# A change to a kernel

A Trainium2 kernel in raw Bass. Each change is traced through the code before it is run; then its result is given, and at the end why.

## The inputs

From the reference program:

~~~python
kernel_name = 'mk_flamingo_gated_d1_seqx_r4_825e32'
~~~

The reference program's inputs, by name, type and shape:

~~~text
x: float32 [4, 512, 512]
ctx_1024: float32 [4, 512, 256]
g_xattn: float32 [1]
g_ffn: float32 [1]
L0_xattn_Wq: float32 [128, 256]
L0_xattn_bq: float32 [128]
L0_xattn_Wk: float32 [128, 256]
L0_xattn_bk: float32 [128]
L0_ffn_W_up: float32 [2048, 512]
L0_ffn_W_gate: float32 [2048, 512]
L0_ffn_W_down: float32 [512, 2048]
~~~

## The kernel

This version passes the check below.

~~~python
from contextlib import ExitStack
import concourse.bass as bass
from concourse import mybir
def gated_block_kernel(nc, x, xT, ctxT, wqkT, bqk, gates, wugT, wdT, out):
    F32, F16, BF16 = mybir.dt.float32, mybir.dt.float16, mybir.dt.bfloat16
    ALU, ACT, AX = mybir.AluOpType, mybir.ActivationFunctionType, mybir.AxisListType
    ds = bass.ds
    P = 128
    NB, ROWS, DM = x.shape
    NC = ctxT.shape[2]
    KD = DM // P
    NT = ROWS // P
    NE = wdT.shape[1]
    WCOLS = NE * KD * P
    NABS = 4
    ACOLS = WCOLS // NABS
    TCH = WCOLS // (2 * NT)
    LN_EPS, Q_EPS = 1e-5, 1e-8
    XS = 2.0 ** 10
    HS = 2.0 ** -3
    assert (NB, NT, KD, NE) == (4, 4, 4, 16) and DM * XS * XS < 65504.0 ** 2 and DM * DM * HS < 65504.0
    stack = ExitStack()
    with stack:
        def sb(name, shape, dt=F32):
            return stack.enter_context(nc.sbuf_tensor(name, shape, dt))
        def sem(name):
            return stack.enter_context(nc.semaphore(name))
        x_sb = sb("x_sb", [P, NB * NT * DM])
        xt_sb = sb("xt_sb", [P, NT, KD, P])
        xh = sb("xh", [P, NB * KD * ROWS], F16)
        xl = sb("xl", [P, NB * KD * ROWS], F16)
        w_st = sb("w_st", [P, 2 * WCOLS])
        t_ug = sb("t_ug", [P, 2 * WCOLS], BF16)
        NCTX, NQK, NAT = NC * ROWS, ROWS, KD * ROWS
        shared = sb("shared", [P, NCTX + 2 * NQK + 2 * NAT + 2 * DM])
        o = 0
        ctx_sb = shared[:, o:o + NCTX]; o += NCTX
        q_sb = shared[:, o:o + NQK]; o += NQK
        k_sb = shared[:, o:o + NQK]; o += NQK
        AT0 = o; o += 2 * NAT
        p_sb = [shared[:, o + j * DM:o + (j + 1) * DM] for j in range(2)]
        t_d = shared[:, 0:WCOLS // 2].bitcast(BF16)
        o = AT0 + NAT
        a_sb = [shared[:, o + j * ROWS:o + (j + 1) * ROWS] for j in range(2)]; o += 2 * ROWS
        h_sb = [shared[:, o + j * ROWS:o + (j + 1) * ROWS] for j in range(2)]; o += 2 * ROWS
        hh = [shared[:, o + j * ROWS // 2:o + (j + 1) * ROWS // 2].bitcast(F16) for j in range(2)]; o += ROWS
        hl = [shared[:, o + j * ROWS // 2:o + (j + 1) * ROWS // 2].bitcast(F16) for j in range(2)]; o += ROWS
        x2n = [sb(f"x2n{j}", [P, DM]) for j in range(2)]
        below = sb("below", [P, TCH], BF16)
        wqk = sb("wqk", [P, NC, 2, P])
        bqk_sb = sb("bqk_sb", [P, 2])
        gate_sb = sb("gate_sb", [P, 2])
        tanh_sb = sb("tanh_sb", [P, 2])
        warm = sb("warm", [P, 2])
        ident = sb("ident", [P, P])
        mhalf = sb("mhalf", [P, 1])
        mone = sb("mone", [P, 1])
        nmax = sb("nmax", [P, NT])
        zsum = sb("zsum", [P, NT])
        rz = sb("rz", [P, NT])
        st1, mv1 = sb("st1", [P, NT, 6]), sb("mv1", [P, NT, 2])
        st2, mv2 = sb("st2", [P, NT, 6]), sb("mv2", [P, NT, 2])
        ve1, r1, tr1, km1 = (sb(n, [P, NT]) for n in ("ve1", "r1", "tr1", "km1"))
        ve2, r2 = sb("ve2", [P, NT]), sb("r2", [P, NT])
        wabs_all = sb("wabs", [P, 3 * 2 * NT])
        wabs = wabs_all[:, :].rearrange("p (m c) -> p m c", m=3)
        wabs_gate = wabs[:, 1, :]
        wred = sb("wred", [P, 3, 8])
        scale = sb("scale", [P, 3])
        thr = sb("thr", [P, 3])
        nthr = sb("nthr", [P, 3])
        su = sb("su", [P, 1])
        kap0, kap = sb("kap0", [P, 1]), sb("kap", [P, 1])
        c0, c1, c_out = sb("c0", [P, 1]), sb("c1", [P, 1]), sb("c_out", [P, 1])
        bank = [stack.enter_context(nc.psum_tensor(f"bank{j}", [P, 512], F32)) for j in range(8)]
        ps_q, ps_k = bank[0], bank[1]
        ps_e = bank[2:4]
        ps_x = bank[4:6]
        ps_pt, ps_x2t = bank[6], bank[7]
        ps_up, ps_gate = [bank[0], bank[2]], [bank[1], bank[3]]
        ps_o = bank[4:8]
        d_qk, d_gate, d_ctx, d_x, d_out = (sem(n) for n in ("d_qk", "d_gate", "d_ctx", "d_x", "d_out"))
        d_xt = [sem(f"d_xt{i}") for i in range(NT)]
        d_w = [[sem(f"d_w{m}{c}") for c in range(NABS)] for m in range(3)]
        s_id, s_const, s_tanh, s_abs, s_red, s_thr, s_coef = (
            sem(n) for n in ("s_id", "s_const", "s_tanh", "s_abs", "s_red", "s_thr", "s_coef"))
        s_proj, s_e, s_pt, s_xm, s_x2t = (sem(n) for n in ("s_proj", "s_e", "s_pt", "s_xm", "s_x2t"))
        s_qk, s_exp, s_at, s_y, s_xh = (sem(n) for n in ("s_qk", "s_exp", "s_at", "s_y", "s_xh"))
        s_max, s_rz, s_pn, s_bs, s_ln1, s_x1, s_ln2, s_x2n, s_xl = (
            sem(n) for n in ("s_max", "s_rz", "s_pn", "s_bs", "s_ln1", "s_x1", "s_ln2", "s_x2n", "s_xl"))
        s_below, s_below_d, s_tug, s_td = (sem(n) for n in ("s_below", "s_below_d", "s_tug", "s_td"))
        s_pool, s_r1, s_r2 = sem("s_pool"), sem("s_r1"), sem("s_r2")
        s_up, s_gt, s_dn, s_bank = (sem(n) for n in ("s_up", "s_gt", "s_dn", "s_bank"))
        s_a, s_hh, s_h, s_hl, s_out = (sem(n) for n in ("s_a", "s_hh", "s_h", "s_hl", "s_out"))
        def x_tile(b, i):
            return x_sb[:, ds(b * (NT * DM) + i * DM, DM)]
        def at_batch(b):
            return shared[:, ds((b % 2) * NAT + AT0, NAT)].rearrange("p (k m) -> p k m", k=KD)
        def ln_batch(t, b):
            return t[:, ds(b * (KD * ROWS), KD * ROWS)].rearrange("p (k t) -> p k t", k=KD)
        def begins(b, i):
            return isinstance(b, int) and b == 0 and i >= 2
        def e_bank(b, i):
            return (ps_x if begins(b, i) else ps_e)[i % 2][:, :]
        def p_rows(b, i):
            return shared[:, AT0 + NAT + (i % 2) * DM:AT0 + NAT + (i % 2 + 1) * DM] if begins(b, i) else p_sb[i % 2]
        def hold(eng, s, value):
            eng.wait_ge(s, value)
            eng.nop(nofuse=True)
        block = stack.enter_context(nc.Block())
        @block.sync
        def _(sp):
            sp.dma_start(wqk[:, :, :, :], wqkT).then_inc(d_qk, 16)
            sp.dma_start(bqk_sb[:, :], bqk).then_inc(d_qk, 16)
            def load_ctx(b):
                sp.dma_start(ctx_sb, ctxT[ds(b, 1)].rearrange("b p c r -> p (b c r)")).then_inc(d_ctx, 16)
            def load_xt(b, i):
                sp.dma_start(xt_sb[:, i, :, :],
                             xT[ds(b, 1), i].rearrange("b p k t -> p (b k) t")).then_inc(d_xt[i], 16)
            load_ctx(0)
            sp.dma_start(gate_sb[:, :], gates).then_inc(d_gate, 16)
            for i in range(NT):
                load_xt(0, i)
            for c in range(NABS):
                if c == 1:
                    sp.wait_ge(s_proj, 2)
                    load_ctx(1)
                sp.dma_start(w_st[:, c * ACOLS:(c + 1) * ACOLS],
                             wugT[0][:, c * ACOLS:(c + 1) * ACOLS]).then_inc(d_w[0][c], 16)
            for c in range(NABS):
                sp.dma_start(w_st[:, WCOLS + c * ACOLS:WCOLS + (c + 1) * ACOLS],
                             wugT[1][:, c * ACOLS:(c + 1) * ACOLS]).then_inc(d_w[1][c], 16)
            with sp.Fori(0, NB - 2) as b:
                sp.wait_ge(s_proj, b * 2 + 4)
                load_ctx(b + 2)
                for i in range(NT):
                    sp.wait_ge(s_xm, b * NT + i + 1)
                    load_xt(b + 1, i)
            def load_down(c):
                sp.wait_ge(s_tug, 2 * c + 2)
                sp.dma_start(w_st[:, c * ACOLS:(c + 1) * ACOLS],
                             wdT.rearrange("p e n -> p (e n)")[:, c * ACOLS:(c + 1) * ACOLS]).then_inc(d_w[2][c], 16)
            load_down(0)
            load_down(1)
            for i in range(NT):
                sp.wait_ge(s_xm, (NB - 2) * NT + i + 1)
                load_xt(NB - 1, i)
                if i == 2:
                    load_down(2)
            load_down(3)
            with sp.Fori(0, NB) as b:
                for j in range(NT):
                    sp.wait_ge(s_out, b * NT + j + 1)
                    sp.dma_start(out[ds(b, 1), j * P:(j + 1) * P, :].rearrange("b p n -> p (b n)"),
                                 x_tile(b, j)).then_inc(d_out, 16)
            sp.wait_ge(d_out, 16 * NB * NT)
        @block.gpsimd
        def _(pool):
            def load_x(b):
                if b > 0:
                    pool.wait_ge(d_x, 16 * b)
                pool.dma_start(x_sb[:, b * NT * DM:(b + 1) * NT * DM].rearrange("p (i n) -> p i n", i=NT),
                               x[b].rearrange("(i p) n -> p i n", p=P)).then_inc(d_x, 16)
            pool.memset(ident[:, :], 0.0).then_inc(s_id, 1)
            pool.memset(mhalf[:, :], -0.5).then_inc(s_const, 1)
            pool.memset(mone[:, :], -1.0).then_inc(s_const, 1)
            pool.wait_ge(s_id, 1)
            pool.affine_select(out=ident[:, :], in_=ident[:, :], compare_op=ALU.not_equal, fill=1.0, base=0,
                               pattern=[[-1, P]], channel_multiplier=1).then_inc(s_id, 1)
            pool.wait_ge(d_qk, 32)
            load_x(0)
            reds = [0]
            def red(ins):
                reds[0] += 1
                ins.then_inc(s_red, 1)
                pool.wait_ge(s_red, reds[0])
            def weight_scale(m):
                pool.wait_ge(s_abs, (NABS, NABS + 2 * NT, 2 * NABS + 2 * NT)[m])
                if m == 1:
                    red(pool.tensor_tensor(wred[:, m, 0:4], wabs[:, m, 0:4], wabs[:, m, 4:8], ALU.add))
                four = wred[:, m, 0:4] if m == 1 else wabs[:, m, 0:4]
                red(pool.tensor_tensor(wred[:, m, 4:6], four[:, 0:2], four[:, 2:4], ALU.add))
                red(pool.tensor_tensor(wred[:, m, 6:7], wred[:, m, 4:5], wred[:, m, 5:6], ALU.add))
                red(pool.partition_all_reduce(wred[:, m, 7:8], wred[:, m, 6:7], P, bass.bass_isa.ReduceOp.add))
                red(pool.tensor_scalar(scale[:, m:m + 1], wred[:, m, 7:8], 1.0 / (P * WCOLS), Q_EPS, ALU.mult, ALU.add))
                red(pool.tensor_scalar(thr[:, m:m + 1], scale[:, m:m + 1], 0.5, 0.0, ALU.mult, ALU.add))
                pool.tensor_scalar(nthr[:, m:m + 1], scale[:, m:m + 1], -0.5, 0.0, ALU.mult, ALU.add).then_inc(s_thr, 1)
            def rstd1(b, i):
                n = 3 * i if isinstance(b, int) and b == 0 and i < 2 else (b * NT + i) * 5 - 2
                hold(pool, s_ln1, b * NT + i + 1)
                pool.tensor_scalar(ve1[:, i:i + 1], mv1[:, i, 1:2], LN_EPS, 1.0, ALU.add, ALU.mult).then_inc(s_pool, 1)
                hold(pool, s_pool, n + 1)
                pool.tensor_tensor(r1[:, i:i + 1], ve1[:, i:i + 1], mhalf[:, :], ALU.pow).then_inc(s_pool, 1)
                hold(pool, s_pool, n + 2)
                pool.tensor_tensor(tr1[:, i:i + 1], r1[:, i:i + 1], tanh_sb[:, 0:1], ALU.mult).then_inc(s_pool, 1)
                hold(pool, s_pool, n + 3)
                pool.tensor_scalar(km1[:, i:i + 1], mv1[:, i, 0:1], tr1[:, i:i + 1], -1.0, ALU.mult, ALU.mult)\
                    .then_inc(s_r1, 1)
            def rstd2(b, i, final=False):
                n = (b * NT + i) * 5 + 6 - (3 if final else 0)
                hold(pool, s_ln2, b * NT + i + 1)
                pool.tensor_scalar(ve2[:, i:i + 1], mv2[:, i, 1:2], LN_EPS, XS ** -2, ALU.add, ALU.mult)\
                    .then_inc(s_pool, 1)
                hold(pool, s_pool, n + 1)
                pool.tensor_tensor(r2[:, i:i + 1], ve2[:, i:i + 1], mhalf[:, :], ALU.pow).then_inc(s_pool, 1)
                hold(pool, s_pool, n + 2)
                pool.nop().then_inc(s_r2, 1)
            pool.wait_ge(s_tanh, 1)
            pool.wait_ge(s_const, 2)
            rstd1(0, 0)
            rstd1(0, 1)
            load_x(1)
            def attention(b, first=False, last=False):
                for i in range(NT):
                    rstd2(b, i, final=last and i == NT - 1)
                    if i + 2 < NT:
                        rstd1(b, i + 2)
                    elif not last:
                        rstd1(b + 1, i + 2 - NT)
                    if first and i == 1:
                        load_x(2)
                    if last and i == 0:
                        weight_scale(1)
                if first:
                    load_x(3)
                    weight_scale(0)
                    red(pool.tensor_scalar(kap0[:, :], scale[:, 0:1], XS / HS, 0.0, ALU.mult, ALU.add))
                    red(pool.tensor_tensor(kap[:, :], kap0[:, :], mone[:, :], ALU.pow))
                    pool.tensor_scalar(su[:, :], scale[:, 0:1], 1.0 / XS, 0.0, ALU.mult, ALU.add).then_inc(s_coef, 1)
                if last:
                    weight_scale(2)
            attention(0, first=True)
            with pool.Fori(1, NB - 1) as b:
                attention(b)
            attention(NB - 1, last=True)
            red(pool.tensor_tensor(c0[:, :], scale[:, 0:1], scale[:, 1:2], ALU.mult))
            red(pool.tensor_scalar(c1[:, :], scale[:, 2:3], c0[:, :], 1.0 / HS, ALU.mult, ALU.mult))
            pool.tensor_tensor(c_out[:, :], c1[:, :], tanh_sb[:, 1:2], ALU.mult).then_inc(s_coef, 1)
        @block.tensor
        def _(pe):
            def project(b, m):
                if m == 0:
                    pe.wait_ge(d_ctx, (b + 1) * 16)
                for c in range(NC):
                    last = pe.matmul((ps_q, ps_k)[m][:, :], wqk[:, c, m, :], ctx_sb[:, c * ROWS:(c + 1) * ROWS],
                                     start=(c == 0), stop=(c == NC - 1))
                last.then_inc(s_proj, 1)
            def energy(b, i):
                if i == 0:
                    pe.wait_ge(s_qk, b * 2 + 2)
                if i >= 2 and not begins(b, i):
                    pe.wait_ge(s_exp, b * NT + i - 1)
                pe.matmul(e_bank(b, i), q_sb[:, i * P:(i + 1) * P], k_sb, start=True, stop=True).then_inc(s_e, 1)
            def transpose_p(b, i):
                pe.wait_ge(s_pn, b * NT + i + 1)
                pe.wait_ge(s_at, b * NT + i)
                for k in range(KD):
                    last = pe.transpose(ps_pt[:, k * P:(k + 1) * P], p_rows(b, i)[:, k * P:(k + 1) * P], ident[:, :])
                last.then_inc(s_pt, 1)
            def mix(b, i):
                if i == 0:
                    pe.wait_ge(s_at, b * NT + NT)
                pe.wait_ge(d_xt[i], (b + 1) * 16)
                if not (isinstance(b, int) and b * NT + i < 2):
                    pe.wait_ge(s_x1, b * NT + i - 1)
                at = at_batch(b)
                for k in range(KD):
                    last = pe.matmul(ps_x[i % 2][:, :], xt_sb[:, i, k, :], at[:, k, :],
                                     start=(k == 0), stop=(k == KD - 1))
                last.then_inc(s_xm, 1)
            def transpose_x(g, i):
                pe.wait_ge(s_x2n, g + 1)
                pe.wait_ge(s_xl, g)
                for k in range(KD):
                    last = pe.transpose(ps_x2t[:, k * P:(k + 1) * P], x2n[i % 2][:, k * P:(k + 1) * P], ident[:, :])
                last.then_inc(s_x2t, 1)
            pe.wait_ge(d_qk, 32)
            pe.wait_ge(s_id, 2)
            project(0, 0)
            project(0, 1)
            for i in range(NT):
                energy(0, i)
            for i in range(NT - 1):
                if i == NT - 2:
                    project(1, 0)
                transpose_p(0, i)
            def attention(b, first=False, last=False):
                if not (first or last):
                    project(b + 1, 0)
                if not (first or last):
                    transpose_x(b * NT - 2, NT - 2)
                transpose_p(b, NT - 1)
                if not last:
                    project(b + 1, 1)
                for i in range(NT):
                    if not last and i == NT - 1:
                        transpose_p(b + 1, NT - 2)
                    mix(b, i)
                    if last:
                        transpose_x(b * NT + i - 2, (i - 2) % NT)
                    if not last:
                        if i == 0:
                            energy(b + 1, 0)
                            energy(b + 1, 1)
                        elif i < NT - 1:
                            transpose_p(b + 1, i - 1)
                        if i in (1, 2):
                            energy(b + 1, i + 1)
                    if not last and not (first and i == 0) and i < NT - 1:
                        transpose_x(b * NT + i - 1, i - 1)
            attention(0, first=True)
            with pe.Fori(1, NB - 1) as b:
                attention(b)
            attention(NB - 1, last=True)
            def up_gate(b, e, par, free=True, head=False, between=None):
                if free:
                    pe.wait_ge(s_h, b * NE + e - 1)
                hi, lo = ln_batch(xh, b), ln_batch(xl, b)
                for m, (ps, done) in enumerate(((ps_up, s_up), (ps_gate, s_gt))):
                    if head and m == 1:
                        pe.wait_ge(s_tug, e + (WCOLS // TCH + 1))
                    for k in range(KD):
                        w = t_ug[:, ds(e * (KD * P) + (m * WCOLS + k * P), P)]
                        pe.matmul(ps[par][:, :], w, hi[:, k, :], start=(k == 0), stop=False)
                        last = pe.matmul(ps[par][:, :], w, lo[:, k, :], start=False, stop=(k == KD - 1))
                    last.then_inc(done, 1)
                    if m == 0 and between:
                        between()
            def down(b, e, par, first=False, last=False, head=False):
                if head:
                    pe.wait_ge(s_td, e + 1)
                pe.wait_ge(s_hl, b * NE + e + 1)
                w = t_d[:, ds(e * DM, DM)]
                for j in range(NT):
                    if first and not head:
                        pe.wait_ge(s_out, b * NT + j - (NT - 1))
                    pe.matmul(ps_o[j][:, :], hh[par][:, j * P:(j + 1) * P], w, start=first, stop=False)
                    ins = pe.matmul(ps_o[j][:, :], hl[par][:, j * P:(j + 1) * P], w, start=False, stop=last)
                    if last:
                        ins.then_inc(s_bank, 1)
                    elif j == NT - 1:
                        ins.then_inc(s_dn, 1)
            def ffn(b, head=False, tail=False):
                up_gate(b, 1, 1, free=not head, head=head,
                        between=(lambda: transpose_x(NB * NT - 1, NT - 1)) if head else None)
                down(b, 0, 0, first=True, head=head)
                with pe.Fori(1, NE // 2) as r:
                    up_gate(b, r * 2, 0, head=head)
                    down(b, r * 2 - 1, 1, head=head)
                    up_gate(b, r * 2 + 1, 1, head=head)
                    down(b, r * 2, 0, head=head)
                if not tail:
                    up_gate(b + 1, 0, 0)
                down(b, NE - 1, 1, last=True, head=head)
            up_gate(0, 0, 0, free=False, head=True)
            transpose_x(NB * NT - 2, NT - 2)
            ffn(0, head=True)
            with pe.Fori(1, NB - 1) as b:
                ffn(b)
            ffn(NB - 1, tail=True)
        @block.scalar
        def _(act):
            def sum_abs(m, c):
                act.wait_ge(d_w[m][c], 16)
                cols = slice(c * ACOLS, (c + 1) * ACOLS)
                junk = (t_d if m == 2 else t_ug)[:, cols]
                act.activation(junk, w_st[:, cols], ACT.Abs, accum_out=wabs[:, m, c:c + 1]).then_inc(s_abs, 1)
            def sum_abs_gate(chunk):
                cols = ds(chunk * TCH + WCOLS, TCH)
                act.activation(t_ug[:, cols], w_st[:, cols], ACT.Abs,
                               accum_out=wabs_gate[:, ds(chunk, 1)]).then_inc(s_abs, 1)
            def bias_qk(b, m):
                if m == 0 and not (isinstance(b, int) and b == 0):
                    act.wait_ge(s_e, b * NT)
                act.wait_ge(s_proj, b * 2 + m + 1)
                act.activation((q_sb, k_sb)[m], (ps_q, ps_k)[m][:, :], ACT.Identity,
                               bias=bqk_sb[:, m:m + 1]).then_inc(s_qk, 1)
            def exp_row(b, i):
                if not (isinstance(b, int) and b == 0):
                    act.wait_ge(s_pt, b * NT + i - 1)
                act.wait_ge(s_max, b * NT + i + 1)
                act.activation(p_rows(b, i), e_bank(b, i), ACT.Exp, bias=nmax[:, i:i + 1],
                               accum_out=zsum[:, i:i + 1]).then_inc(s_exp, 1)
            def norm_p(b, i):
                act.wait_ge(s_rz, b * NT + i + 1)
                act.activation(p_rows(b, i), p_rows(b, i), ACT.Copy, scale=rz[:, i:i + 1]).then_inc(s_pn, 1)
            def copy_at(b, i):
                act.wait_ge(s_pt, b * NT + i + 1)
                act.activation(at_batch(b)[:, :, i * P:(i + 1) * P],
                               ps_pt[:, :].rearrange("p (k m) -> p k m", k=KD), ACT.Copy).then_inc(s_at, 1)
            def shift_x(b, i):
                act.wait_ge(s_r1, b * NT + i + 1)
                act.activation(x_tile(b, i), x_tile(b, i), ACT.Identity, bias=km1[:, i:i + 1]).then_inc(s_y, 1)
            def high_x(b, i, g):
                act.wait_ge(s_x2t, g + 1)
                act.activation(ln_batch(xh, b)[:, :, i * P:(i + 1) * P],
                               ps_x2t[:, :].rearrange("p (k t) -> p k t", k=KD), ACT.Copy).then_inc(s_xh, 1)
            act.wait_ge(d_gate, 16)
            act.activation(tanh_sb[:, :], gate_sb[:, :], ACT.Tanh).then_inc(s_tanh, 1)
            act.wait_ge(d_qk, 32)
            bias_qk(0, 0)
            bias_qk(0, 1)
            for i in range(NT):
                exp_row(0, i)
                if i > 0:
                    norm_p(0, i - 1)
            copy_at(0, 0)
            norm_p(0, NT - 1)
            for i in range(1, NT - 1):
                copy_at(0, i)
            def attention(b, first=False, last=False):
                if not last:
                    bias_qk(b + 1, 0)
                if not (first or last):
                    high_x(b - 1, NT - 2, b * NT - 2)
                copy_at(b, NT - 1)
                shift_x(b, 0)
                if last:
                    act.activation(warm[:, :], tanh_sb[:, :], ACT.Silu)
                else:
                    bias_qk(b + 1, 1)
                if first:
                    sum_abs(0, 0)
                    sum_abs(0, 1)
                elif not last:
                    sum_abs_gate(b * NT - NT)
                    sum_abs_gate(b * NT + (1 - NT))
                for i in range(NT):
                    if not last and i == NT - 1:
                        copy_at(b + 1, NT - 2)
                        norm_p(b + 1, NT - 1)
                    if last:
                        high_x(b if i > 1 else b - 1, (i - 2) % NT, b * NT + i - 2)
                    elif i == 0:
                        exp_row(b + 1, 0)
                        exp_row(b + 1, 1)
                        if not first:
                            high_x(b - 1, NT - 1, b * NT - 1)
                        norm_p(b + 1, 0)
                        norm_p(b + 1, 1)
                    elif i < NT - 1:
                        copy_at(b + 1, i - 1)
                        exp_row(b + 1, i + 1)
                        high_x(b, i - 1, b * NT + i - 1)
                        if i == 1:
                            norm_p(b + 1, 2)
                    if i < NT - 1:
                        shift_x(b, i + 1)
                    if first and i in (0, 3):
                        sum_abs(0, 2 + (i > 0))
                    elif first:
                        pass
                    elif last:
                        sum_abs(2, i)
                    elif i < 2:
                        sum_abs_gate(b * NT + (i + 2 - NT))
            attention(0, first=True)
            for c in range(NABS):
                act.wait_ge(d_w[1][c], 16)
            with act.Fori(1, NB - 1) as b:
                attention(b)
            attention(NB - 1, last=True)
            high_x(NB - 1, NT - 2, NB * NT - 2)
            def silu(b, e, par, head=False):
                act.wait_ge(s_up, b * NE + e + 1)
                if not head:
                    act.wait_ge(s_h, b * NE + e - 1)
                act.activation(a_sb[par], ps_up[par][:, :], ACT.Silu, scale=su[:, :]).then_inc(s_a, 1)
            def high_h(b, e, par, head=False):
                act.wait_ge(s_h, b * NE + e + 1)
                if isinstance(e, int) and e == 1 and not head:
                    act.wait_ge(s_bank, b * NT)
                elif isinstance(e, int) and e == 0 and not head:
                    act.wait_ge(s_dn, b * (NE - 1))
                elif not isinstance(e, int):
                    act.wait_ge(s_dn, b * (NE - 1) + e - 1)
                act.activation(hh[par], h_sb[par], ACT.Copy).then_inc(s_hh, 1)
            def ffn(b, head=False):
                for e in range(2):
                    silu(b, e, e, head)
                    if head and e == 0:
                        high_x(NB - 1, NT - 1, NB * NT - 1)
                    high_h(b, e, e, head)
                with act.Fori(1, NE // 2) as r:
                    for e in range(2):
                        silu(b, r * 2 + e, e)
                        high_h(b, r * 2 + e, e)
            act.wait_ge(s_coef, 1)
            ffn(0, head=True)
            with act.Fori(1, NB) as b:
                ffn(b)
        @block.vector
        def _(dve):
            def row_max(b, i):
                dve.wait_ge(s_e, b * NT + i + 1)
                dve.tensor_reduce(nmax[:, i:i + 1], e_bank(b, i), AX.X, ALU.max, negate=True).then_inc(s_max, 1)
            def row_rsum(b, i):
                hold(dve, s_exp, b * NT + i + 1)
                dve.reciprocal(rz[:, i:i + 1], zsum[:, i:i + 1]).then_inc(s_rz, 1)
            def stats1(b, i):
                if i == 0:
                    hold(dve, d_x, (b + 1) * 16)
                dve.bn_stats(st1[:, i, :], x_tile(b, i)).then_inc(s_bs, 1)
            def aggregate1(b, i):
                early = isinstance(b, int) and b == 0 and i < 2
                hold(dve, s_bs, i + 1 if early else (b * NT + i) * 2)
                dve.bn_aggr(mv1[:, i, :], st1[:, i, :]).then_inc(s_ln1, 1)
            def make_x1(b, i):
                dve.wait_ge(s_y, b * NT + i + 1)
                hold(dve, s_xm, b * NT + i + 1)
                dve.scalar_tensor_tensor(x_tile(b, i), ps_x[i % 2][:, :], tr1[:, i:i + 1], x_tile(b, i),
                                         ALU.mult, ALU.add).then_inc(s_x1, 1)
            def stats2(b, i):
                hold(dve, s_x1, b * NT + i + 1)
                dve.bn_stats(st2[:, i, :], x_tile(b, i)).then_inc(s_bs, 1)
            def aggregate2(b, i, n):
                hold(dve, s_bs, n)
                dve.bn_aggr(mv2[:, i, :], st2[:, i, :]).then_inc(s_ln2, 1)
            def norm_x1(b, i):
                if not (isinstance(b, int) and b * NT + i < 2):
                    dve.wait_ge(s_x2t, b * NT + i - 1)
                hold(dve, s_r2, b * NT + i + 1)
                dve.tensor_scalar(x2n[i % 2][:, :], x_tile(b, i), mv2[:, i, 0:1], r2[:, i:i + 1],
                                  ALU.subtract, ALU.mult).then_inc(s_x2n, 1)
            def low_x(b, i, g):
                hold(dve, s_xh, g + 1)
                cols = slice(i * P, (i + 1) * P)
                dve.tensor_tensor(ln_batch(xl, b)[:, :, cols], ps_x2t[:, :].rearrange("p (k t) -> p k t", k=KD),
                                  ln_batch(xh, b)[:, :, cols], ALU.subtract).then_inc(s_xl, 1)
            def is_below(at, n, m, tmp, done):
                dve.tensor_scalar(tmp, w_st[:, ds(at, n)], nthr[:, m:m + 1], None, ALU.is_lt).then_inc(done, 1)
            def is_above_less(dst, at, n, m, tmp, done):
                dve.scalar_tensor_tensor(dst, w_st[:, ds(at, n)], thr[:, m:m + 1], tmp,
                                         ALU.is_gt, ALU.subtract).then_inc(done, 1)
            def up_below(chunk):
                is_below(chunk * TCH, TCH, 0, below[:, :], s_below)
            def up_ternary(chunk):
                hold(dve, s_below, chunk + 1)
                is_above_less(t_ug[:, ds(chunk * TCH, TCH)], chunk * TCH, TCH, 0, below[:, :], s_tug)
            def ternary_gate(e):
                hold(dve, s_tug, e + WCOLS // TCH)
                is_below(e * DM + WCOLS, DM, 1, below[:, 0:DM], s_below)
                hold(dve, s_below, e + WCOLS // TCH + 1)
                is_above_less(t_ug[:, ds(e * DM + WCOLS, DM)], e * DM + WCOLS, DM, 1, below[:, 0:DM], s_tug)
            def ternary_down(e):
                is_below(e * DM, DM, 2, below[:, DM:2 * DM], s_below_d)
                hold(dve, s_below_d, e + 1)
                is_above_less(t_d[:, ds(e * DM, DM)], e * DM, DM, 2, below[:, DM:2 * DM], s_td)
            row_max(0, 0)
            for i in range(NT):
                if i + 1 < NT:
                    row_max(0, i + 1)
                row_rsum(0, i)
            for i in range(2):
                stats1(0, i)
                aggregate1(0, i)
            def attention(b, first=False, last=False):
                for i in range(NT):
                    nb, ni = (b, i + 2) if i + 2 < NT else (b + 1, i + 2 - NT)
                    more = not (last and i + 2 >= NT)
                    if i == 0 and not (first or last):
                        low_x(b - 1, NT - 2, b * NT - 2)
                    make_x1(b, i)
                    if not last and i == 0:
                        row_max(b + 1, 0)
                    if not last and i < NT - 1:
                        row_max(b + 1, i + 1)
                    stats2(b, i)
                    if more:
                        stats1(nb, ni)
                    aggregate2(b, i, NB * NT * 2 if last and i == NT - 1 else (b * NT + i) * 2 + 3)
                    if more:
                        aggregate1(nb, ni)
                    if not last and i == 0:
                        row_rsum(b + 1, 0)
                    if not last and i < NT - 1:
                        row_rsum(b + 1, i + 1)
                    if last:
                        low_x(b if i > 1 else b - 1, (i - 2) % NT, b * NT + i - 2)
                    if not last and 0 < i < NT - 1:
                        low_x(b, i - 1, b * NT + i - 1)
                    if i == 0 and not (first or last):
                        low_x(b - 1, NT - 1, b * NT - 1)
                    if not (first or last):
                        up_below(b * NT + (i - NT))
                    norm_x1(b, i)
                    if not (first or last):
                        up_ternary(b * NT + (i - NT))
                    if last and i in (1, 2):
                        if i == 1:
                            dve.wait_ge(s_thr, 2)
                        ternary_gate(i - 1)
            attention(0, first=True)
            dve.wait_ge(s_thr, 1)
            with dve.Fori(1, NB - 1) as b:
                attention(b)
            attention(NB - 1, last=True)
            low_x(NB - 1, NT - 2, NB * NT - 2)
            def make_h(b, e, par, head=False):
                if not head:
                    dve.wait_ge(s_hh, b * NE + e - 1)
                dve.wait_ge(s_gt, b * NE + e + 1)
                hold(dve, s_a, b * NE + e + 1)
                dve.scalar_tensor_tensor(h_sb[par], a_sb[par], kap[:, :], ps_gate[par][:, :],
                                         ALU.mult, ALU.mult).then_inc(s_h, 1)
            def low_h(b, e, par):
                hold(dve, s_hh, b * NE + e + 1)
                dve.tensor_tensor(hl[par], h_sb[par], hh[par], ALU.subtract).then_inc(s_hl, 1)
            def ffn(b, head=False):
                def pair(e0, end=False):
                    for j in range(2):
                        e = e0 + j
                        make_h(b, e, j, head and isinstance(e0, int) and e0 == 0)
                        if head and isinstance(e, int) and e == 0:
                            low_x(NB - 1, NT - 1, NB * NT - 1)
                        low_h(b, e, j)
                        if head and not (end and j == 1):
                            ternary_down(e + 1)
                        if head and not end:
                            ternary_gate(e + 2)
                pair(0)
                with dve.Fori(1, NE // 2 - 1) as r:
                    pair(r * 2)
                pair(NE - 2, end=True)
                for j in range(NT):
                    hold(dve, s_bank, b * NT + j + 1)
                    if head and j == 0:
                        dve.wait_ge(s_coef, 2)
                    dve.scalar_tensor_tensor(x_tile(b, j), ps_o[j][:, :], c_out[:, :], x_tile(b, j),
                                             ALU.mult, ALU.add).then_inc(s_out, 1)
            dve.wait_ge(s_thr, 3)
            ternary_down(0)
            ffn(0, head=True)
            with dve.Fori(1, NB) as b:
                ffn(b)
def kernel(x, ctx_1024, g_xattn, g_ffn, L0_xattn_Wq, L0_xattn_bq, L0_xattn_Wk, L0_xattn_bk,
           L0_ffn_W_up, L0_ffn_W_gate, L0_ffn_W_down):
    import numpy as np
    import concourse.bacc as bacc
    from concourse.bass_utils import run_bass_kernel_spmd
    P = 128
    f = np.ascontiguousarray
    x, ctx = np.asarray(x), np.asarray(ctx_1024)
    NB, T, D = x.shape
    C = ctx.shape[2]
    E = L0_ffn_W_up.shape[0]
    def in_chunks(w):
        return np.asarray(w).reshape(E // P, P, D // P, P).transpose(3, 0, 2, 1).reshape(P, -1)
    wqk = np.stack([np.asarray(L0_xattn_Wq).T, np.asarray(L0_xattn_Wk).T], 1)
    arrays = {
        "x": f(x),
        "xT": f(x.reshape(NB, T // P, P, D // P, P).transpose(0, 1, 4, 3, 2)),
        "ctxT": f(ctx.reshape(NB, T, C // P, P).transpose(0, 3, 2, 1)),
        "wqkT": f(wqk.reshape(C // P, P, 2, P).transpose(1, 0, 2, 3)),
        "bqk": f(np.stack([np.asarray(L0_xattn_bq), np.asarray(L0_xattn_bk)], 1)),
        "gates": f(np.broadcast_to(np.stack([np.asarray(g_xattn)[0], np.asarray(g_ffn)[0]])[None, :], (P, 2))),
        "wugT": f(np.stack([in_chunks(L0_ffn_W_up), in_chunks(L0_ffn_W_gate)])),
        "wdT": f(np.asarray(L0_ffn_W_down).T.reshape(E // P, P, D).transpose(1, 0, 2)),
    }
    nc = bacc.Bacc("TRN2", target_bir_lowering=False, num_devices=1)
    aps = [nc.dram_tensor(f"in_{n}", a.shape, mybir.dt.from_np(a.dtype), kind="ExternalInput").ap()
           for n, a in arrays.items()]
    out = nc.dram_tensor("out", (NB, T, D), mybir.dt.float32, kind="ExternalOutput").ap()
    gated_block_kernel(nc, *aps, out)
    r = run_bass_kernel_spmd(nc, [{f"in_{n}": a for n, a in arrays.items()}], core_ids=[0])
    return r.results[0]["out"]
~~~

## The check

Each version is built for the chip and then run in the instruction-level simulator with its race detector on. The run must end, and the outputs must be finite and agree with the reference within bounds. A version can fail by a data race, a semaphore race, a deadlock, NaN or inf, wrong values, a read of memory that it has not written, or a refusal by the build. The simulator fills memory that was never written with NaN and refuses most reads of bytes that still belong to an earlier tile.

## Change 1, to the kernel above

~~~diff
--- before.py
+++ after.py
@@ -211,6 +211,8 @@
             rstd1(0, 1)
             load_x(1)
             def attention(b, first=False, last=False):
+                if last:
+                    weight_scale(1)
                 for i in range(NT):
                     rstd2(b, i, final=last and i == NT - 1)
                     if i + 2 < NT:
@@ -219,8 +221,6 @@
                         rstd1(b + 1, i + 2 - NT)
                     if first and i == 1:
                         load_x(2)
-                    if last and i == 0:
-                        weight_scale(1)
                 if first:
                     load_x(3)
                     weight_scale(0)
@@ -334,6 +334,8 @@
                 for j in range(NT):
                     if first and not head:
                         pe.wait_ge(s_out, b * NT + j - (NT - 1))
+                    if first and head and j == NT - 1:
+                        pe.wait_ge(s_xl, NB * NT)
                     pe.matmul(ps_o[j][:, :], hh[par][:, j * P:(j + 1) * P], w, start=first, stop=False)
                     ins = pe.matmul(ps_o[j][:, :], hl[par][:, j * P:(j + 1) * P], w, start=False, stop=last)
                     if last:
@@ -543,6 +545,8 @@
                 hold(dve, s_below, e + WCOLS // TCH + 1)
                 is_above_less(t_ug[:, ds(e * DM + WCOLS, DM)], e * DM + WCOLS, DM, 1, below[:, 0:DM], s_tug)
             def ternary_down(e):
+                if isinstance(e, int) and e == 1:
+                    hold(dve, s_td, 1)
                 is_below(e * DM, DM, 2, below[:, DM:2 * DM], s_below_d)
                 hold(dve, s_below_d, e + 1)
                 is_above_less(t_d[:, ds(e * DM, DM)], e * DM, DM, 2, below[:, DM:2 * DM], s_td)
@@ -566,30 +570,34 @@
                     if not last and i < NT - 1:
                         row_max(b + 1, i + 1)
                     stats2(b, i)
-                    if more:
+                    if last and i < 2:
+                        low_x(b - 1, i + NT - 2, b * NT + i - 2)
+                    elif more:
                         stats1(nb, ni)
                     aggregate2(b, i, NB * NT * 2 if last and i == NT - 1 else (b * NT + i) * 2 + 3)
+                    if last and i < 2:
+                        stats1(nb, ni)
                     if more:
                         aggregate1(nb, ni)
                     if not last and i == 0:
                         row_rsum(b + 1, 0)
                     if not last and i < NT - 1:
                         row_rsum(b + 1, i + 1)
-                    if last:
-                        low_x(b if i > 1 else b - 1, (i - 2) % NT, b * NT + i - 2)
+                    if last and i > 1:
+                        low_x(b, i - 2, b * NT + i - 2)
                     if not last and 0 < i < NT - 1:
                         low_x(b, i - 1, b * NT + i - 1)
                     if i == 0 and not (first or last):
                         low_x(b - 1, NT - 1, b * NT - 1)
                     if not (first or last):
                         up_below(b * NT + (i - NT))
+                    if last and i == 1:
+                        dve.wait_ge(s_thr, 2)
+                    if last and i in (1, 3):
+                        ternary_gate(i // 2)
                     norm_x1(b, i)
                     if not (first or last):
                         up_ternary(b * NT + (i - NT))
-                    if last and i in (1, 2):
-                        if i == 1:
-                            dve.wait_ge(s_thr, 2)
-                        ternary_gate(i - 1)
             attention(0, first=True)
             dve.wait_ge(s_thr, 1)
             with dve.Fori(1, NB - 1) as b:
@@ -612,8 +620,11 @@
                         e = e0 + j
                         make_h(b, e, j, head and isinstance(e0, int) and e0 == 0)
                         if head and isinstance(e, int) and e == 0:
+                            dve.wait_ge(s_thr, 3)
+                            ternary_down(0)
+                        low_h(b, e, j)
+                        if head and isinstance(e, int) and e == 0:
                             low_x(NB - 1, NT - 1, NB * NT - 1)
-                        low_h(b, e, j)
                         if head and not (end and j == 1):
                             ternary_down(e + 1)
                         if head and not end:
@@ -628,8 +639,6 @@
                         dve.wait_ge(s_coef, 2)
                     dve.scalar_tensor_tensor(x_tile(b, j), ps_o[j][:, :], c_out[:, :], x_tile(b, j),
                                              ALU.mult, ALU.add).then_inc(s_out, 1)
-            dve.wait_ge(s_thr, 3)
-            ternary_down(0)
             ffn(0, head=True)
             with dve.Fori(1, NB) as b:
                 ffn(b)
~~~

### Trace

1. Hunks in order.
   - Pool: `weight_scale(1)` moves from after `rstd2(3, 0)`/`rstd1(3, 2)` to the head of the last attention (s_abs, s_red, s_thr, wabs, wred, scale, thr, nthr).
   - PE: in `down`, for first, head and j == 3, `pe.wait_ge(s_xl, 16)` is added before bank 7 is written.
   - DVE: `ternary_down(1)` gains a hold on s_td at 1.
   - DVE last attention: for i = 0, 1, `low_x` for tiles 10, 11 moves between `stats2` and `aggregate2`, and `stats1` moves behind `aggregate2`. `ternary_gate(0)` and `(1)` move to before `norm_x1` at i = 1 and 3, together with the s_thr wait.
   - DVE ffn head: the s_thr ≥ 3 wait and `ternary_down(0)` move behind `make_h(0,0)`. `low_h(0,0)` now precedes `low_x` of tile 15.
   - DVE: the old wait and `ternary_down(0)` before `ffn` go.

2. Sizes: WCOLS = 16·4·128 = 8192, TCH = 8192/8 = 1024, ACOLS = 2048. There are eight up chunks, so s_tug is 8 after the b = 1, 2 loop.

3. Pool. The moved block waits for s_abs ≥ 4 + 8 = 12. ACT gives 4 from `sum_abs(0, ·)` and four gate chunks in each of b = 1 and b = 2, the twelfth in attention(2) at i = 1. Can that ACT instruction need anything Pool issues after this point? Pool has already finished `rstd1(3,0)` and `rstd1(3,1)`, and ACT at that place waits only on attention(2) and the energies of batch 3. No cycle. The Python counter `reds` still counts in issue order, scale 0, then 1, then 2. s_pool values in `rstd1`/`rstd2` are untouched, because `red` uses s_red. ACT may already be writing wabs m = 2, which are other columns.

4. DVE s_bs counts in the last attention. Two stats precede everything and each tile adds two, so tile 12 begins at 26.
   - i = 0: `stats2` makes 27 and `aggregate2` holds 12·2+3 = 27. Then `stats1(3,2)` makes 28 and `aggregate1` holds 14·2 = 28.
   - i = 1: 29 and hold 29, then 30 and hold 30.
   - i = 2: 31, hold 31. i = 3: 32, hold 32.
   For i < 2 `stats1` is issued once per trip: the `elif more` arm is skipped and the later `if last and i < 2` issues it. Each bn_aggr therefore waits for its own bn_stats.

5. Can the earlier `low_x` deadlock? At i = 0 it is `low_x(2, 2, 10)`, holding s_xh ≥ 11. ACT `high_x(2,2,10)` waits s_x2t ≥ 11, from PE `transpose_x(10)` after `mix(3,0)`, which waits s_x2n ≥ 11 and s_xl ≥ 10, both from earlier DVE work. `mix(3,0)` needs s_x1 ≥ 11, also earlier. At i = 1, `low_x(2, 3, 11)` needs `transpose_x(11)` (s_xl ≥ 11, just given) and ACT `high_x(11)`. Ahead of that on ACT are `shift_x(3,1)`, whose s_r1 = 14 comes from Pool's attention(2), and `sum_abs(2,0)`, whose load needs s_tug ≥ 2. `shift_x(3,2)`, needing Pool's later `rstd1(3,2)`, stands behind `high_x(11)`. Nothing waits backwards.

6. At i = 2 and 3 the call `low_x(b, i - 2, 12 + i - 2)` gives tiles 12 and 13, the same arguments as before. `low_x` for 14 follows the loop. The total reaches 15 before ffn and 16 with the final one.

7. Gate ternaries. `ternary_gate(0)` holds s_tug ≥ 8 and `(1)` holds s_tug ≥ 9, matching their order. The s_thr ≥ 2 wait comes before the first; it carries s_abs ≥ 12 and with it ACT's junk writes in t_ug and ACT's waits on d_w[1]. Pool signals it before `rstd2(3,0)`, so DVE at i = 1 is not held by its own later work. PE's head `up_gate(0,0)` needs s_tug 9 and `up_gate(0,1)` needs 10; both come before DVE enters ffn.

8. What did the removed s_thr ≥ 3 wait protect for `make_h(0,0)`? That instruction reads kap. Pool writes kap under `red`, waits, then increments s_coef through su. ACT waits s_coef ≥ 1 before `silu(0,0)`, and DVE holds s_a ≥ 1. The s_thr ≥ 2 wait also lies after kap in Pool's order. `make_h` writes h_sb[0], over the odd-batch AT region. Its last reader is `mix(3,3)`, ahead on PE of the matmuls that give s_gt ≥ 1, which `make_h` waits for.

9. `ternary_down(0)` at its new place reads w_st, thr and nthr column 2, and writes below[512:1024] and t_d[0:512]. `dve.wait_ge(s_thr, 3)` directly ahead carries s_abs ≥ 16, hence ACT's d_w[2] waits and its junk writes into t_d. below[512:] was last read by `up_ternary(7)`, covered by the s_tug ≥ 8 hold. s_thr 3 needs `sum_abs(2,3)` and Pool's last attention, neither of which needs ffn work from DVE.

10. Reuse of below[512:] by `ternary_down(1)`: fewer instructions now stand between. The added `hold(dve, s_td, 1)` waits for the read in `ternary_down(0)` before the rewrite. For e = 2 and on, the previous trip's `ternary_gate` still has its s_below hold in between. Inside Fori e is not an int, so the branch is skipped.

11. The swap of `low_h(0,0)` and `low_x(15)`. ps_o[3] is bank[7], the same bank as ps_x2t. Formerly s_hl ≥ 1 implied `low_x(15)` had ended. Now it does not, and PE could write bank 7 while DVE reads it, which the Trainium skill's PSUM page names a collision. PE's down(0,0) reaches j = 3 with first and head true and meets `pe.wait_ge(s_xl, NB * NT)` = 16, the last `low_x`. ACT's `high_x(15)` read is covered as well, through `low_x`'s hold on s_xh ≥ 16. Banks 4, 5 and 6 had their last readers in attention. xl of tile 15 is read by PE only for batch 3, after this wait.

12. Cycle test at the ffn head. PE issues `up_gate(0,1)` up part, `transpose_x(15)` (s_x2n 16, s_xl 15, both done), and the gate part. ACT then runs `high_x(15)`, then `high_h(0,0)` after s_h 1. DVE goes `make_h`, `ternary_down(0)`, `low_h` (s_hh 1), `low_x` (s_xh 16). PE `down(0,0)` waits s_td 1, s_hl 1 and, at j = 3, s_xl 16. DVE needs nothing from `down` for any of these.

13. No fault remains. The riskiest new access is PE's write of bank 7 against the delayed `low_x(15)`, closed by `pe.wait_ge(s_xl, NB * NT)`. Arithmetic and operands are unchanged, so values should match. The forecast is a pass.

Verdict before the run: it passes the check (chance of passing: 93 in 100).

### Result

The version passed the check.

## Why change 1 passed

A near version failed with a data race:

~~~text
PsumBankConflict: PSUM bank conflict (core 0): PE WRITE(bank7) and the earlier DVE READ(bank7) both use PSUM bank 7, partitions 0-31, and nothing orders them: the earlier instruction is DVE instruction #168 and engine PE is only synchronized with DVE instructions through #167.
Prior Instruction I-2720 : DVE TensorTensor out=[dt.float16@xl_set+6528:[[8192, 128], [512, 4], [1, 128]]] in=[dt.float32@bank7_set:[[512, 128], [1, 512]], dt.float16@xh_set+6528:[[8192, 128], [512, 4], [1, 128]]] op=AluOpType.subtract  update:S[s_xl]++1
[cut]
~~~

From that version to this one:

~~~diff
--- before.py
+++ after.py
@@ -335,4 +335,6 @@
                     if first and not head:
                         pe.wait_ge(s_out, b * NT + j - (NT - 1))
+                    if first and head and j == NT - 1:
+                        pe.wait_ge(s_xl, NB * NT)
                     pe.matmul(ps_o[j][:, :], hh[par][:, j * P:(j + 1) * P], w, start=first, stop=False)
                     ins = pe.matmul(ps_o[j][:, :], hl[par][:, j * P:(j + 1) * P], w, start=False, stop=last)
~~~

Moving `low_h(b, e, j)` ahead of `low_x(NB - 1, NT - 1, NB * NT - 1)` was the easiest place to break. `ps_o = bank[4:8]`, so `ps_o[3]` is bank 7, the same bank as `ps_x2t`. In the kernel before the change, `low_x` for tile 15 stood before `low_h(0,0)`, so `pe.wait_ge(s_hl, b * NE + e + 1)` also covered that read. After the swap s_hl ≥ 1 covers DVE's work only through `low_h(0,0)`.

The line that keeps it right is `pe.wait_ge(s_xl, NB * NT)` in `down` at j = 3. s_xl reaches 16 only when the last `low_x` completes.

The near version differs by exactly that wait and its condition. Its message names a DVE subtract that reads bank7, writes `xl_set+6528` and updates s_xl. 6528 = 3·2048 + 3·128, which is batch 3, tile 3. PE is synchronized only through #167, one short of the reader #168; #167 is likely `low_h(0,0)`. The PE writer is not printed; likely it is the first `ps_o[3]` matmul of `down(0,0)`.

The deciding rule is in the message and in the PSUM page of the Trainium skill: two engines' accesses to one bank and quadrant must be ordered.

On a chip. No chip run of this version is shown, and a pass in the simulator leaves that open.

The trace in hindsight. The forecast was right. Step 11 decided it: it found the shared bank 7, the lost cover from s_hl and the wait on s_xl at 16, and the near version bears this out: its message names bank 7 and a cover that ends one instruction short of the reader, and adding that wait is the whole difference to the version that passed. Recounted: s_bs 27 to 32 in the last attention, s_abs 12 and 16, s_tug 8 to 10, s_xl 15 before ffn and 16 after. The pass settles, for the simulator, the doubts on deadlock in steps 5 and 12 and on the reuse of below in step 10. What removing `hold(dve, s_td, 1)` would do is not run.

To carry over. When a PSUM read is moved behind the instruction whose semaphore another engine waits on, check whether that wait also guarded the read's bank, and look for a new wait that covers the read before the next write to that bank.
